# A change to a kernel

A Trainium2 kernel in Tile for eight cores. Each change is traced through the code before it is run; then its result is given, and at the end why.

## The reference

~~~python
import numpy as np
import jax
import jax.numpy as jnp
def _softmax(x, axis=-1):
    return jax.nn.softmax(x, axis=axis)
def _gelu(x):
    return jax.nn.gelu(x, approximate=True)
def _silu(x):
    return jax.nn.silu(x)
def _sigmoid(x):
    return jax.nn.sigmoid(x)
def _layernorm(x, axis=-1, eps=1e-05):
    m = jnp.mean(x, axis=axis, keepdims=True)
    v = jnp.var(x, axis=axis, keepdims=True)
    return (x - m) / jnp.sqrt(v + eps)
def _scatter_add(tgt, idx, src, axis=0):
    return tgt.at[idx].add(src)
def _segment_sum(src, seg, n):
    return jax.ops.segment_sum(src, seg, n)
kernel_name = 'mk_sandwich_d1_jaxref_r4_15874d'
def setup_float32(seed: int=0):
    np.random.seed(seed)
    _w = jnp.asarray
    def _L0_attn_setup():
        import jax, jax.numpy as jnp
        import numpy as np
        import math
        D_MODEL = 1024
        NUM_HEADS = 32
        NUM_KV_HEADS = 8
        HEAD_DIM = D_MODEL // NUM_HEADS
        GROUP = NUM_HEADS // NUM_KV_HEADS
        SEQ_LEN = 512
        BATCH = 2
        ROPE_THETA = 10000.0
        def apply_rope(x, start_pos=0):
            b, h, s, hd = x.shape
            inv_freq = 1.0 / ROPE_THETA ** (jnp.arange(0, hd, 2, dtype=jnp.float32) / hd)
            pos = jnp.arange(start_pos, start_pos + s, dtype=jnp.float32)
            ang = pos[:, None] * inv_freq[None, :]
            cos = jnp.cos(ang).astype(x.dtype)
            sin = jnp.sin(ang).astype(x.dtype)
            xr = x[..., 0::2]
            xi = x[..., 1::2]
            out_r = xr * cos - xi * sin
            out_i = xr * sin + xi * cos
            return jnp.stack([out_r, out_i], axis=-1).reshape(b, h, s, hd)
        key = jax.random.key(0)
        ks = jax.random.split(key, 5)
        qkv_dim = HEAD_DIM * (NUM_HEADS + 2 * NUM_KV_HEADS)
        scale = 1.0 / math.sqrt(D_MODEL)
        return {'x': jax.random.normal(ks[0], (BATCH, SEQ_LEN, D_MODEL), jnp.float32), 'w_qkv': jax.random.normal(ks[1], (qkv_dim, D_MODEL), jnp.float32) * scale, 'b_qkv': jax.random.normal(ks[2], (qkv_dim,), jnp.float32) * 0.01, 'w_o': jax.random.normal(ks[3], (D_MODEL, D_MODEL), jnp.float32) * scale, 'b_o': jax.random.normal(ks[4], (D_MODEL,), jnp.float32) * 0.01}
    _L0_attn_in = _L0_attn_setup()
    def _L0_ffn_setup():
        import jax, jax.numpy as jnp
        import numpy as np
        B, S, D_IN, D_OUT = (2, 512, 1024, 1024)
        E, K, R = (8, 2, 16)
        SCALING = 32.0 / 16.0
        key = jax.random.key(0)
        ks = jax.random.split(key, 6)
        x = jax.random.normal(ks[0], (B, S, D_IN), dtype=jnp.float32)
        gate_w = jax.random.normal(ks[1], (E, D_IN), dtype=jnp.float32) * 0.02
        base_w = jax.random.normal(ks[2], (D_OUT, D_IN), dtype=jnp.float32) * 0.02
        base_b = jax.random.normal(ks[3], (D_OUT,), dtype=jnp.float32) * 0.02
        lora_A = jax.random.normal(ks[4], (E, R, D_IN), dtype=jnp.float32) * 0.02
        lora_B = jax.random.normal(ks[5], (E, D_OUT, R), dtype=jnp.float32) * 0.02
        return {'x': x, 'gate_w': gate_w, 'base_w': base_w, 'base_b': base_b, 'lora_A': lora_A, 'lora_B': lora_B}
    _L0_ffn_in = _L0_ffn_setup()
    _d = {'L0_attn_x': _L0_attn_in['x'], 'L0_attn_w_qkv': _L0_attn_in['w_qkv'], 'L0_attn_b_qkv': _L0_attn_in['b_qkv'], 'L0_attn_w_o': _L0_attn_in['w_o'], 'L0_attn_b_o': _L0_attn_in['b_o'], 'L0_ffn_gate_w': _L0_ffn_in['gate_w'], 'L0_ffn_base_w': _L0_ffn_in['base_w'], 'L0_ffn_base_b': _L0_ffn_in['base_b'], 'L0_ffn_lora_A': _L0_ffn_in['lora_A'], 'L0_ffn_lora_B': _L0_ffn_in['lora_B']}
    _x0 = _d['L0_attn_x']
    _d['L0_attn_x'] = jax.random.normal(jax.random.fold_in(jax.random.key(0), 1), (4, 512, 1024), dtype=_x0.dtype)
    del _x0
    return _d
def reference_float32(L0_attn_x, L0_attn_w_qkv, L0_attn_b_qkv, L0_attn_w_o, L0_attn_b_o, L0_ffn_gate_w, L0_ffn_base_w, L0_ffn_base_b, L0_ffn_lora_A, L0_ffn_lora_B):
    def _L0_attn_ref(x, w_qkv, b_qkv, w_o, b_o):
        import jax, jax.numpy as jnp
        import numpy as np
        import math
        D_MODEL = 1024
        NUM_HEADS = 32
        NUM_KV_HEADS = 8
        HEAD_DIM = D_MODEL // NUM_HEADS
        GROUP = NUM_HEADS // NUM_KV_HEADS
        SEQ_LEN = 512
        BATCH = 2
        ROPE_THETA = 10000.0
        def apply_rope(x, start_pos=0):
            b, h, s, hd = x.shape
            inv_freq = 1.0 / ROPE_THETA ** (jnp.arange(0, hd, 2, dtype=jnp.float32) / hd)
            pos = jnp.arange(start_pos, start_pos + s, dtype=jnp.float32)
            ang = pos[:, None] * inv_freq[None, :]
            cos = jnp.cos(ang).astype(x.dtype)
            sin = jnp.sin(ang).astype(x.dtype)
            xr = x[..., 0::2]
            xi = x[..., 1::2]
            out_r = xr * cos - xi * sin
            out_i = xr * sin + xi * cos
            return jnp.stack([out_r, out_i], axis=-1).reshape(b, h, s, hd)
        bs, seq_len, d_model = x.shape
        qkv = x @ w_qkv.T + b_qkv
        q_dim = NUM_HEADS * HEAD_DIM
        kv_dim = NUM_KV_HEADS * HEAD_DIM
        q, k, v = jnp.split(qkv, [q_dim, q_dim + kv_dim], axis=-1)
        q = q.reshape(bs, seq_len, NUM_HEADS, HEAD_DIM).transpose(0, 2, 1, 3)
        k = k.reshape(bs, seq_len, NUM_KV_HEADS, HEAD_DIM).transpose(0, 2, 1, 3)
        v = v.reshape(bs, seq_len, NUM_KV_HEADS, HEAD_DIM).transpose(0, 2, 1, 3)
        q = apply_rope(q, 0)
        k = apply_rope(k, 0)
        k = jnp.repeat(k, GROUP, axis=1)
        v = jnp.repeat(v, GROUP, axis=1)
        scores = jnp.einsum('bhqd,bhkd->bhqk', q, k) / math.sqrt(HEAD_DIM)
        causal = jnp.tril(jnp.ones((seq_len, seq_len), dtype=bool))
        scores = jnp.where(causal[None, None, :, :], scores, jnp.float32(-1e+20))
        attn = jax.nn.softmax(scores, axis=-1)
        out = jnp.einsum('bhqk,bhkd->bhqd', attn, v)
        out = out.transpose(0, 2, 1, 3).reshape(bs, seq_len, d_model)
        return out @ w_o.T + b_o
    def _L0_ffn_ref(x, gate_w, base_w, base_b, lora_A, lora_B):
        import jax, jax.numpy as jnp
        import numpy as np
        B, S, D_IN, D_OUT = (2, 512, 1024, 1024)
        E, K, R = (8, 2, 16)
        SCALING = 32.0 / 16.0
        gate_logits = jnp.einsum('bsd,ed->bse', x, gate_w)
        weights, selected = jax.lax.top_k(gate_logits, K)
        weights = jax.nn.softmax(weights.astype(jnp.float32), axis=2).astype(x.dtype)
        result = jnp.einsum('bsd,od->bso', x, base_w) + base_b
        w_full = jnp.sum(jax.nn.one_hot(selected, E, dtype=x.dtype) * weights[..., None], axis=2)
        low = jnp.einsum('bsd,erd->ebsr', x, lora_A)
        lora_out = jnp.einsum('ebsr,eor,bse->bso', low, lora_B, w_full)
        result = result + SCALING * lora_out
        return result
    x = L0_attn_x
    x = x + _layernorm(_L0_attn_ref(_layernorm(x, axis=-1), L0_attn_w_qkv, L0_attn_b_qkv, L0_attn_w_o, L0_attn_b_o), axis=-1)
    x = x + _layernorm(_L0_ffn_ref(_layernorm(x, axis=-1), L0_ffn_gate_w, L0_ffn_base_w, L0_ffn_base_b, L0_ffn_lora_A, L0_ffn_lora_B), axis=-1)
    return x
_drawn_inputs = setup_float32
def setup_float32(seed=0):
    import zlib
    import numpy as np
    out = dict(_drawn_inputs(seed))
    spreads = {}
    factors = {'L0_ffn_base_b': 3.351}
    for name, (base, spread) in spreads.items():
        noise = np.random.default_rng([zlib.crc32(name.encode()), seed]).standard_normal(out[name].shape)
        drawn = base * np.exp(spread * noise) if base else spread * noise
        out[name] = jnp.asarray(drawn.astype(out[name].dtype))
    for name, factor in factors.items():
        out[name] = (out[name] * factor).astype(out[name].dtype)
    return out
def setup_inputs():
    return {k: jnp.asarray(v).astype(jnp.bfloat16) for k, v in setup_float32(0).items()}
def reference(**inputs):
    out = reference_float32(**{k: v.astype(jnp.float32) for k, v in inputs.items()})
    return jax.tree.map(lambda v: v.astype(jnp.bfloat16), out)
~~~

## The kernel

This version passes the check below. Parts that the changes do not touch are left out, as marked.

~~~python
import math
from contextlib import ExitStack
import ml_dtypes
import numpy as np
import concourse.bass as bass
import concourse.tile as tile
from concourse import mybir
from concourse.kernels.custom_comms.operand import DstId, remote_transfer
from concourse.libnrt import (
    PhysicalAddress,
    get_dma_mask_from_physical,
    logical_to_physical_core_id,
)
BF = mybir.dt.bfloat16
F32 = mybir.dt.float32
ACT = mybir.ActivationFunctionType
ALU = mybir.AluOpType
AX = mybir.AxisListType
GROUPS = [list(range(8))]
EPS = 1e-5
def input_shard_spec():
    return {
        "L0_attn_x": (("core_a", "core_b"), None, None),
        "L0_attn_w_o": (("core_a", "core_b", "hbm"), None),
        "L0_ffn_base_w": (("core_a", "core_b", "hbm"), None),
        "L0_ffn_lora_A": (("core_a", "core_b", "hbm"), None, None),
        "L0_ffn_lora_B": (None, ("core_a", "core_b", "hbm"), None),
    }
# ... lines 29 to 47 left out
C_ID, C_PERM, C_ONE, C_COS, C_SIN, C_BLK, C_END = np.cumsum(
    [0, 128, 128, 128, 512, 512, 4]
).tolist()
SAFE = 63.0
def kernel(tc, ins, outs):
# ... lines 53 to 72 left out
    ):
# ... lines 74 to 76 left out
        xs = ea.tile([128, 4, 1024], BF, name="xs")
        ct = sb.tile([128, C_END], BF, name="ct")
        wq = ea.tile([128, 6, 1024], BF, name="wq")
        wor = ea.tile([128, 1024], BF, name="wor")
        wbs = ea.tile([128, 1024], BF, name="wbs")
        las = ea.tile([16, 1024], BF, name="las")
        lbs = ea.tile([128, 8, 16], BF, name="lbs")
        gws = ea.tile([8, 1024], BF, name="gws")
        brq = ea.tile([1, 768], BF, name="brq")
        brow = ea.tile([1, 512], BF, name="brow")
        brows = sb.tile([128, 2, 1024], BF, name="brows")
        xo = sb.tile([128, 2, 1024], BF, name="xo")
        def load_x(t, eng):
            eng.dma_start(out=xs[:, t, :], in_=x[0, t * 128 : (t + 1) * 128, :])
        def load_q(g):
            rows = w_qkv[bass.ds(hs_sp * 512, 512), :]
            nc.sync.dma_start(
                out=wq[:, g, :],
                in_=rows.rearrange("(j g d) i -> g j d i", j=4, g=4)[g],
            )
        epst = sb.tile([128, 1], F32, name="epst")
        warm = ea.tile([128, 512], BF, name="warm")
        nc.gpsimd.memset(warm[:], 1.0)
        nc.gpsimd.memset(epst[:], EPS)
        minus = sb.tile([128, 128], BF, name="minus")
# ... lines 102 to 138 left out
        pack_o = ea.tile([128, 1024], BF, name="pack_o")
        pack_f = ea.tile([128, 1280], BF, name="pack_f")
        ag_o = sb.tile([128, 8, 1024], BF, name="ag_o")
        ag_f = sb.tile([128, 8, 1280], BF, name="ag_f")
        xa = sb.tile([128, 4, 256], BF, name="xa")
        senders = (1, 2, 4, 5, 3, 6, 7)
        gath = [
            sb.tile([128, 1024], BF, name=f"gath{t}_{r}")
# ... lines 147 to 159 left out
        s_xa, s_out = cc.sems[2], cc.sems[3:17]
        def mm(o, l, r, start=True, stop=True):
            nc.tensor.matmul(o, l, r, start=start, stop=stop, skip_group_check=True)
        def rsqrt(var, scl, name):
            rs = wk.tile([128, 2], F32, name="rs_" + name)
            nc.scalar.activation(
                out=rs[:, 0:1], in_=var, func=ACT.Ln, bias=epst[:], scale=scl
            )
            nc.scalar.activation(
                out=rs[:, 1:2], in_=rs[:, 0:1], func=ACT.Exp, scale=-0.5
            )
            return rs[:, 1:2]
        def ln_stats(halves, name):
            st = wk.tile([128, 2, 6], F32, name="st_" + name)
            for i, h in enumerate(halves):
                nc.vector.bn_stats(out=st[:, i, :], in_=h)
            mv = wk.tile([128, 2], F32, name="mv_" + name)
            nc.vector.bn_aggr(out=mv[:], in_=st[:].rearrange("p a b -> p (a b)"))
            return mv[:, 0:1], rsqrt(mv[:, 1:2], 1.0, name)
        kf = ea.tile([128, 512], BF, name="kf")
        wos = ea.tile([128, 2, 4, 128], BF, name="wos")
        iota = sb.tile([128, 8], F32, name="iota")
        xT = ea.tile([128, 8, 512], BF, name="xT")
        wqT = [ea.tile([128, 8, 128], BF, name=f"wqT{i}") for i in range(6)]
        vs = ea.tile([128, 4, 4, 33], BF, name="vs")
        bcol = sb.tile([128, 6], F32, name="bcol")
        qk = [ea.tile([128, 512], BF, name=f"qk{g}") for g in range(4)]
        sq = [ea.tile([128, 512], BF, name=f"sq{g}") for g in range(5)]
        cosT, sinT = ct[:, C_COS : C_COS + 512], ct[:, C_SIN : C_SIN + 512]
        def evac(eng, dst, src):
            if eng == "act":
                nc.scalar.copy(out=dst, in_=src)
            else:
                nc.vector.tensor_copy(out=dst, in_=src)
        def turn(src, dst, eng, tag="t"):
            pt = ps.tile(
                [128, 8, 128], BF, name="pt", tag=tag,
                bufs={"t": 2, "big": 3}.get(tag, 1),
            )
            for kt in range(8):
                nc.tensor.transpose(pt[:, kt, :], src(kt), ident)
            evac(eng, dst, pt[:])
        def turn_q(i, eng, tag="t"):
            turn(lambda kt: wq[:, i, kt * 128 : (kt + 1) * 128], wqT[i][:], eng, tag)
        xl, mr = {}, {}
        def stats1(t):
            mr[t] = ln_stats([xs[:, t, 0:512], xs[:, t, 512:1024]], "ln1")
        def half_stats1(t, h):
            if h == 0:
                mr[t] = wk.tile([128, 2, 6], F32, name="st_ln1")
            nc.vector.bn_stats(
                out=mr[t][:, h, :], in_=xs[:, t, h * 512 : (h + 1) * 512]
            )
            if h == 1:
                mv = wk.tile([128, 2], F32, name="mv_ln1")
                nc.vector.bn_aggr(out=mv[:], in_=mr[t][:].rearrange("p a b -> p (a b)"))
                mr[t] = mv[:, 0:1], rsqrt(mv[:, 1:2], 1.0, "ln1")
        def stats1_act(t):
            junk = wk.tile([128, 1024], BF, name="junk", bufs=1)
            acc = wk.tile([128, 3], F32, name="acc")
# ... lines 220 to 229 left out
        def norm1(t, negated=False):
            xl[t] = wk.tile([128, 1024], BF, name="xl")
            nc.vector.tensor_scalar(
                out=xl[t][:], in0=xs[:, t, :], scalar1=mr[t][0], scalar2=mr[t][1],
                op0=ALU.add if negated else ALU.subtract, op1=ALU.mult,
            )
        def turn_x(t, eng, tag="t"):
            turn(
                lambda kt: xl[t][:, kt * 128 : (kt + 1) * 128],
                xT[:, :, t * 128 : (t + 1) * 128], eng, tag,
            )
        def proj_mm(pq, g, h, first):
            hs = slice(h * 256, (h + 1) * 256)
            for kt in range(8):
                mm(pq[:, hs], wqT[g][:, kt, :], xT[:, kt, hs], first and kt == 0, kt == 7)
        def rope_in(pq, g, eng):
            qb = wk.tile([128, 512], BF, name="qb", bufs=3)
            if eng == "act":
                nc.scalar.activation(
                    out=qb[:], in_=pq, func=ACT.Identity, bias=bcol[:, g : g + 1]
                )
            else:
                nc.vector.tensor_scalar(
                    out=qb[:], in0=pq, scalar1=bcol[:, g : g + 1], scalar2=None,
                    op0=ALU.add,
                )
            return qb
        def rope_turn(qb):
            pr = ps.tile([128, 512], F32, name="pr", tag="t")
            mm(pr[:], ct[:, C_PERM : C_PERM + 128], qb[:])
            return pr
        def rope_cos(qb, eng):
            t1 = wk.tile([128, 512], BF, name="t1", bufs=3)
            eng.tensor_mul(out=t1[:], in0=qb[:], in1=cosT)
            return t1
        def rope_sin(pr):
            t2 = wk.tile([128, 512], BF, name="t2", bufs=3)
            nc.vector.tensor_mul(out=t2[:], in0=pr[:], in1=sinT)
            return t2
        def rope_sum(g, t1, t2):
            dst = kf if g == 4 else qk[g]
            nc.vector.tensor_add(out=dst[:], in0=t1[:], in1=t2[:])
        def square(g, qb, eng=nc.gpsimd):
            eng.tensor_mul(out=sq[g][:], in0=qb[:], in1=qb[:])
        wbc = ea.tile([128, 1024], BF, name="wbc")
        def centre():
            st = wk.tile([128, 2, 6], F32, name="st_b")
            for i in range(2):
                nc.vector.bn_stats(out=st[:, i, :], in_=wbs[:, i * 512 : (i + 1) * 512])
            mv = wk.tile([128, 2], F32, name="mv_b")
            nc.vector.bn_aggr(out=mv[:], in_=st[:].rearrange("p a b -> p (a b)"))
            nc.vector.tensor_scalar(
                out=wbc[:], in0=wbs[:], scalar1=mv[:, 0:1], scalar2=None,
                op0=ALU.subtract,
            )
        def big():
            return ps.tile([128, 512], F32, name="pqb", tag="big", bufs=3)[:]
# ... lines 287 to 291 left out
        ):
            hs_pe = nc.tensor.partition_id() % 2
            wz = ps.tile([128, 512], F32, name="wz", tag="t")
            for i in range(7):
                mm(wz[:], warm[:, 0:128], warm[:])
            nc.gpsimd.tensor_copy(
                out=brow[:].rearrange("p (g j d) -> p g j d", j=4, g=4),
                in_=brq[:, 0:512].rearrange("p (j g d) -> p g j d", j=4, g=4),
            )
            nc.gpsimd.memset(vs[:, :, :, 32], 1.0)
            nc.gpsimd.iota(
                iota[:], pattern=[[1, 8]], base=0, channel_multiplier=0,
                allow_small_or_imprecise_dtypes=True,
            )
            def idle(n):
                wz = ps.tile([128, 512], F32, name="wz", tag="t")
                for i in range(n):
                    mm(wz[:], warm[:, 0:128], warm[:])
            one = stats1_act(1)
            next(one)
            stats1(0)
            next(one, None)
            half_stats1(2, 0)
            norm1(0)
            half_stats1(2, 1)
            turn_x(0, "act")
            half_stats1(3, 0)
            norm1(1, True)
            half_stats1(3, 1)
            norm1(2)
            norm1(3)
            turn_q(4, "dve", "o0")
            turn_x(1, "act")
            turn_x(2, "act", "big")
            turn_q(0, "act", "o1")
            turn_x(3, "dve", "u")
            pb = ps.tile([128, 6], F32, name="pb", tag="t")
            one1 = ct[0:1, C_ONE : C_ONE + 1]
            pqk, pq0 = big(), [big(), big()]
            proj_mm(pqk, 4, 0, True)
            for g in range(4):
                mm(pb[:, g : g + 1], brow[:, g * 128 : (g + 1) * 128], one1)
            for i in range(2):
                mm(pb[:, 4 + i : 5 + i], brq[:, 512 + 128 * i : 640 + 128 * i], one1)
            nc.vector.tensor_copy(out=bcol[:], in_=pb[:])
            proj_mm(pqk, 4, 1, False)
            qbk = rope_in(pqk, 4, "act")
            t1k = rope_cos(qbk, nc.gpsimd)
            half = [slice(h * 256, (h + 1) * 256) for h in range(2)]
            qb0, t1q, t2q = (
                wk.tile([128, 512], BF, name=n, bufs=3) for n in ("qb", "t1", "t2")
            )
            def rope_half(h):
                nc.scalar.activation(
                    out=qb0[:, half[h]], in_=pq0[h][:, half[h]], func=ACT.Identity,
                    bias=bcol[:, 0:1],
                )
                yield
                nc.vector.tensor_mul(
                    out=t1q[:, half[h]], in0=qb0[:, half[h]], in1=cosT[:, half[h]]
                )
                pr = ps.tile([128, 512], F32, name="pr", tag="t")
                mm(pr[:, 0:256], ct[:, C_PERM : C_PERM + 128], qb0[:, half[h]])
                nc.vector.tensor_mul(
                    out=t2q[:, half[h]], in0=pr[:, 0:256], in1=sinT[:, half[h]]
                )
                nc.vector.tensor_add(
                    out=qk[0][:, half[h]], in0=t1q[:, half[h]], in1=t2q[:, half[h]]
                )
            proj_mm(pq0[0], 0, 0, True)
            prk = rope_turn(qbk)
            proj_mm(pq0[1], 0, 1, True)
            t2k = rope_sin(prk)
            ropes = [rope_half(h) for h in range(2)]
            for r in (0, 0, 1):
                next(ropes[r], None)
            turn_q(5, "act", "o0")
            rope_sum(4, t1k, t2k)
            next(ropes[1], None)
            square(4, qbk)
            square(0, qb0)
            turn_q(1, "act", "o1")
            turn_q(2, "dve", "u")
            turn_q(3, "dve")
            centre()
        def project(g, n):
            pq = ps.tile([128, 512], F32, name="pq", tag="u", bufs=1)
            for kt in range(8):
                mm(pq[:], wqT[g][:, kt, :], xT[:, kt, :], kt == 0, kt == 7)
                if kt % n == n - 1 and kt < 7:
                    yield
            qb = rope_in(pq[:], g, "act")
            yield
            t1 = rope_cos(qb, nc.vector)
            yield
            yield
            rope_sum(g, t1, rope_sin(rope_turn(qb)))
            square(g, qb, nc.vector)
        def packs():
            for a in range(2):
                nc.gpsimd.tensor_copy(
                    out=wos[:, a, :, :].rearrange("p g (j d) -> p g j d", j=4),
                    in_=wor[:, a * 512 : (a + 1) * 512].rearrange(
                        "p (j g d) -> p g j d", j=4, g=4
                    ),
                )
            turn(
                lambda i: wos[:, i // 4, i % 4, :],
                pack_o[:].rearrange("p (a b) -> p a b", a=8), "dve",
            )
            cc.remote_dma_broadcast_einops(
                ag_o[:], pack_o[:], remote_sem=s_ago, repeat="R p f -> S p R f"
            )
            yield
            yield
            turn(
                lambda kt: wbc[:, kt * 128 : (kt + 1) * 128],
                pack_f[:, 0:1024].rearrange("p (a b) -> p a b", a=8), "dve",
            )
            yield
            yield
            pt = ps.tile([128, 8, 128], BF, name="pt", tag="t")
            for kt in range(8):
                nc.tensor.transpose(
                    pt[:, 0, kt * 16 : (kt + 1) * 16],
                    las[:, kt * 128 : (kt + 1) * 128], ident[0:16, 0:16],
                )
                nc.tensor.transpose(
                    pt[:, 2, kt * 8 : (kt + 1) * 8],
                    gws[:, kt * 128 : (kt + 1) * 128], ident[0:8, 0:8],
                )
            nc.tensor.transpose(pt[:, 1, :], lbs[:].rearrange("p e r -> p (e r)"), ident)
            nc.vector.tensor_copy(
                out=pack_f[:, 1024:1280], in_=pt[:, 0:2, :].rearrange("p a b -> p (a b)")
            )
            nc.vector.tensor_copy(
                out=gT[:].rearrange("p a b -> p (a b)"), in_=pt[:, 2, 0:64]
            )
            cc.remote_dma_broadcast_einops(
                ag_f[:], pack_f[:], remote_sem=s_agf, repeat="R p f -> S p R f"
            )
            cc.wait_inc(s_ago, 16, acquire=[ag_o[:]])
            cc.wait_inc(s_agf, 16, acquire=[ag_f[:]])
        gT = sb.tile([128, 8, 8], BF, name="gT")
        nsum = sb.tile([128, 136], F32, name="nsum")
        aT = ea.tile([128, 2, 4, 256], BF, name="aT")
        def row_max(q, mT, mpad, cs):
            m32 = wk.tile([128, 4, 4], F32, name="m32", bufs=1)
            for qt in range(4):
                w = (qt + 1) * 128
                for j in range(4):
                    s = ps.tile([128, 512], F32, name="s", tag="t")
                    rows = slice(32 * j, 32 * j + 32)
                    mm(s[:, 0:w], q[rows, qt * 128 : w], kf[rows, 0:w])
                    junk = wk.tile([128, 512], BF, name="junk", bufs=1)
                    nc.vector.tensor_tensor_reduce(
                        out=junk[:, 0:w], in0=s[:, 0:w], in1=cs[:, 512 - w : 512],
                        scale=1.0, scalar=-3e38, op0=ALU.add, op1=ALU.max,
                        accum_out=m32[:, qt, j : j + 1],
                    )
            nc.gpsimd.tensor_copy(
                out=mpad[:].rearrange("p q (j r) -> p q j r", j=4)[:, :, :, 0],
                in_=m32[:],
            )
            pm = ps.tile([128, 512], BF, name="pm", tag="t")
            for qt in range(4):
                nc.tensor.transpose(
                    pm[:, qt * 128 : (qt + 1) * 128], mpad[:, qt, :], ident
                )
            nc.vector.tensor_copy(out=mT[:], in_=pm[:])
        def tiles_of(kts):
            return [(kt, 0 if kt < 3 else 256, kt * 128) for kt in kts]
        def scores(q, kts, j, mT=None, cs=None):
            rows = slice(32 * j, 32 * j + 32)
            pT = wk.tile([128, 512], BF, name="pT", bufs=8)
            if mT is None:
                st = ps.tile([128, 512], F32, name="st", tag="big", bufs=3)
            else:
                st = ps.tile([128, 512], F32, name="s1", tag="t")
            for kt, c0, q0 in tiles_of(kts):
                dst = st[:, c0 : c0 + 512 - q0]
                mm(dst, kf[rows, q0 : q0 + 128], q[rows, q0:512], True, mT is None)
                if mT is not None:
                    mm(
                        dst, cs[rows, 512 + 128 * j : 640 + 128 * j],
                        mT[rows, q0:512], False, True,
                    )
            w = 384 if len(kts) == 2 else 512 - q0
            nc.scalar.activation(
                out=pT[:, 0:w], in_=st[:, 0:w], func=ACT.Exp, scale=scale
            )
            n = len(kts)
            diag = pT[:].rearrange("p (a b) -> p a b", a=2)[:, 0:n, 0:128]
            nc.gpsimd.affine_select(
                out=diag, in_=diag, pattern=[[0, n], [1, 128]],
                compare_op=ALU.is_ge, fill=0.0, base=0, channel_multiplier=-1,
            )
            return pT
        def new_po():
            po = [ps.tile([128, 512], F32, name="po", tag=f"o{h}", bufs=1) for h in range(2)]
            return [t[:, 0:264].rearrange("p (t j e) -> p t j e", t=2, j=4) for t in po]
        def weigh(po, kts, j, pT):
            for kt, c0, q0 in tiles_of(kts):
                for qt in range(kt, 4):
                    c = c0 + qt * 128 - q0
                    mm(
                        po[qt // 2][:, qt % 2, j, 0:33], pT[:, c : c + 128],
                        vs[:, kt, j, :],
                        kt == 0 and j == 0 and qt % 2 == 0, kt == qt,
                    )
        def normalise(po, h):
            rz = wk.tile([128, 2, 4], F32, name="rz")
            am = wk.tile([128, 2, 4, 32], BF, name="am")
            nc.vector.reciprocal(out=rz[:], in_=po[h][:, :, :, 32])
            nc.vector.tensor_mul(
                out=am[:], in0=po[h][:, :, :, 0:32],
                in1=rz[:].unsqueeze(3).to_broadcast([128, 2, 4, 32]),
            )
            return am
        def flip(dst, am):
            pa = ps.tile([128, 2, 128], BF, name="pa", tag="t")
            for i in range(2):
                nc.tensor.transpose(
                    pa[:, i, :], am[:, i, :, :].rearrange("p j d -> p (j d)"), ident
                )
            nc.vector.tensor_scalar(
                out=dst, in0=pa[:].rearrange("p a b -> p (a b)"),
                scalar1=bcol[:, 5:6], scalar2=None, op0=ALU.add,
            )
        def check_norms():
            pn = ps.tile([128, 5, 4, 4], F32, name="pn", tag="u", bufs=1)
            for g in range(5):
                for t in range(4):
                    mm(
                        pn[:, g, t, :], sq[g][:, t * 128 : (t + 1) * 128],
                        ct[:, C_BLK : C_BLK + 4],
                    )
                yield
            n2 = sb.tile([128, 2], BF, name="n2")
            nc.vector.tensor_reduce(
                out=n2[:, 0:1], in_=pn[:, 0:4, :, :].rearrange("p a b c -> p (a b c)"),
                axis=AX.X, op=ALU.max,
            )
            nc.vector.tensor_reduce(
                out=n2[:, 1:2], in_=pn[:, 4, :, :].rearrange("p b c -> p (b c)"),
                axis=AX.X, op=ALU.max,
            )
            yield
            yield
            yield
            pn2 = ps.tile([1, 2, 128], BF, name="pn2", tag="t")
            for i in range(2):
                nc.tensor.transpose(pn2[:, i, :], n2[:, i : i + 1], ident)
            nm = sb.tile([1, 2], F32, name="nm")
            nc.vector.tensor_reduce(out=nm[:], in_=pn2[:], axis=AX.X, op=ALU.max)
            bound = sb.tile([1, 1], F32, name="bound")
            nc.vector.tensor_mul(out=bound[:], in0=nm[:, 0:1], in1=nm[:, 1:2])
            nc.vector.tensor_scalar(
                out=flag[:], in0=bound[:], scalar1=(SAFE / scale) ** 2, scalar2=None,
                op0=ALU.is_gt,
            )
        flag = sb.tile([1, 1], mybir.dt.int32, name="flag")
        def halves(tag):
            if tag == "o":
                return [
                    ps.tile([128, 512], F32, name="pbo", tag=f"o{n}", bufs=1)[:]
                    for n in range(2)
                ]
            return [
                ps.tile([128, 512], F32, name="pbig", tag="big", bufs=3)[:]
                for n in range(2)
            ]
        def wo_bias(py):
            for n in range(2):
                mm(py[n], ident, brows[:, 0, n * 512 : (n + 1) * 512], True, False)
        def wo_part(py, lhs, half, g, last, ns):
            for n in ns:
                mm(
                    py[n].rearrange("p (r o) -> p r o", r=4), lhs,
                    ag_o[:, 4 * n : 4 * n + 4, bass.ds((half * 4 + g) * 128, 128)],
                    False, last,
                )
        def wo_own(py, t, g):
            wo_part(
                py,
                aT[:, bass.ds(hs_pe, 1), g, t * 128 : (t + 1) * 128].rearrange(
                    "p a b -> p (a b)"
                ),
                hs_pe, g, False, (0, 1),
            )
        def wo_other(py, t, g, n):
            wo_part(py, xa[:, g, t * 128 : (t + 1) * 128], 1 - hs_pe, g, g == 3, (n,))
        key_tiles = ((0,), (1,), (2, 3))
        steps = [(g, kts, j) for g in range(4) for kts in key_tiles for j in range(4)]
        def chain(*gens):
            for g in gens:
                yield from g
                yield
        extra = chain(
            project(1, 2), project(2, 2), packs(), project(3, 2), check_norms()
        )
        with tc.manual_schedule(
            engines={mybir.EngineType.PE, mybir.EngineType.DVE}
        ):
            pTs, pos, flips = {}, {}, []
            def step_scores(i):
                g, kts, j = steps[i]
                return scores(qk[g][:], kts, j)
            ahead, per_g = 2, len(steps) // 4
            lags = {}
            for i in range(len(steps)):
                lags.setdefault(i + max(1, 3 - i % per_g // 2), []).append(i)
            for i in range(ahead):
                pTs[i] = step_scores(i)
            pv = ps.tile([128, 4, 128], F32, name="pv", tag="o0", bufs=1)
            for t in range(4):
                for kt in range(8):
                    mm(
                        pv[:, t, :], xT[:, kt, t * 128 : (t + 1) * 128],
                        wqT[5][:, kt, :], t == 0 and kt == 0, kt == 7,
                    )
            nc.vector.tensor_copy(
                out=vs[:, :, :, 0:32], in_=pv[:].rearrange("p t (j d) -> p t j d", j=4)
            )
            def weigh_step(i):
                g, kts, j = steps[i]
                if g not in pos:
                    pos[g] = new_po()
                weigh(pos[g], kts, j, pTs.pop(i))
                if j == 3 and kts[0]:
                    h = kts[0] - 1
                    flips.append((i + 5, aT[:, h, g, :], normalise(pos[g], h)))
            for i in range(len(steps)):
                for k in (i + ahead, i + ahead + 1):
                    if i % 2 == 0 and k < len(steps):
                        pTs[k] = step_scores(k)
                if i == len(steps) - 2:
                    unsafe = nc.values_load(flag[:], min_val=0, max_val=1)
                for s in lags.pop(i, ()):
                    weigh_step(s)
                next(extra, None)
                while flips and flips[0][0] <= i:
                    flip(*flips.pop(0)[1:])
            for _ in extra:
                pass
            assert len(flips) == 1
            flip(*flips.pop()[1:])
            py0 = halves("big")
            wo_bias(py0)
            weigh_step(len(steps) - 1)
            assert not pTs and len(flips) == 1
            early_g = (0, 1, 2)
            wo_own(py0, 0, 0)
            pn = ps.tile([128, 136], F32, name="pn", tag="t")
            def column_sums(kts):
                for kt in kts:
                    mm(pn[:, 128:136], minus[:], gT[:, kt, :], kt == 0, kt == 7)
                    mm(
                        pn[:, 0:128].rearrange("p (e r) -> p e r", e=8), minus[:],
                        ag_f[:, :, 1024 + kt * 16 : 1024 + kt * 16 + 16], False, kt == 7,
                    )
            column_sums(range(2))
            flip(*flips[0][1:])
            column_sums(range(2, 8))
            nc.vector.tensor_copy(out=nsum[:], in_=pn[:])
            wo_own(py0, 0, 1)
            wo_own(py0, 0, 2)
        with tc.If(unsafe > 0):
            cs = ea.tile([128, 1024], BF, name="cs")
            nc.sync.dma_start(out=cs[:], in_=ctab[:, C_END:])
            mT = ea.tile([128, 512], BF, name="mT")
            mpad = ea.tile([128, 4, 128], BF, name="mpad")
            nc.gpsimd.memset(mpad[:], 0.0)
            qg = ea.tile([128, 512], BF, name="qg")
            ag = ea.tile([128, 2, 256], BF, name="ag")
            qa = ea.tile([128, 4, 512], BF, name="qa")
            for g in range(4):
                nc.vector.tensor_copy(out=qa[:, g, :], in_=qk[g][:])
            with tc.For_i(0, 4, 1) as g:
                nc.vector.tensor_copy(
                    out=qg[:], in_=qa[:, bass.ds(g, 1), :].rearrange("p a b -> p (a b)")
                )
                row_max(qg, mT, mpad, cs)
                po = new_po()
                for kts in key_tiles:
                    for j in range(4):
                        weigh(po, kts, j, scores(qg, kts, j, mT, cs))
                for h in range(2):
                    flip(ag[:, h, :], normalise(po, h))
                nc.vector.tensor_copy(
                    out=aT[:, :, bass.ds(g, 1), :].rearrange("p h a b -> p h (a b)"),
                    in_=ag[:],
                )
            wo_bias(py0)
            for g in early_g:
                wo_own(py0, 0, g)
        for arm in tc.SwitchCoreId([mybir.EngineType.Pool], n=128):
            rank = arm.logical % 8
            base = arm.logical - rank
            dst = logical_to_physical_core_id(
                base + (rank ^ 1), arm.node_id_4, trn_type="TRN2"
            )
            pa = PhysicalAddress.from_phys(dst)
            free = get_dma_mask_from_physical(arm.pa.phys, dst)
            engines = [e for e in range(16) if free >> e & 1]
            cc.remote_dma_fused(
                [
                    remote_transfer(
                        dst_ids=[DstId(rid=pa.rid, pnc=pa.pnc)],
                        dma_engine_mask=sum(1 << e for e in engines[8 * i : 8 * i + 8]),
                        remote_sem=s_xa.sem,
                        src=aT[:, ~rank & 1, 2 * i : 2 * i + 2, :].rearrange(
                            "p a b -> p (a b)"
                        ),
                        dst=xa[:, 2 * i : 2 * i + 2, :].rearrange("p a b -> p (a b)"),
                    )
                    for i in range(2)
                ]
            )
        cc.wait_inc(s_xa, 16, acquire=[xa[:]])
        def store(ob, t):
            cols = [slice(n * 512, (n + 1) * 512) for n in range(2)]
            for arm in tc.SwitchCoreId(
                [mybir.EngineType.Pool, mybir.EngineType.SP], n=128
            ):
                rank = arm.logical % 8
                phys = [
                    logical_to_physical_core_id(
                        arm.logical - rank + r, arm.node_id_4, trn_type="TRN2"
                    )
                    for r in range(8)
                ]
                masks = [get_dma_mask_from_physical(p, phys[0]) for p in phys]
                if rank:
                    pa = PhysicalAddress.from_phys(phys[0])
                    k = len(senders) * t + senders.index(rank)
                    for n in (1, 0) if rank in (1, 2, 4) else (0, 1):
                        cc.remote_dma_fused(
                            [
                                remote_transfer(
                                    dst_ids=[DstId(rid=pa.rid, pnc=pa.pnc)],
                                    dma_engine_mask=masks[rank],
                                    remote_sem=s_out[k].sem,
                                    src=ob[n][:],
                                    dst=gath[k][:, cols[n]],
                                )
                            ]
                        )
                else:
                    for n in (1, 0):
                        nc.sync.dma_start(
                            out=of[t * 128 : (t + 1) * 128, cols[n]], in_=ob[n][:]
                        )
                    for i, r in enumerate(senders):
                        k = len(senders) * t + i
                        cc.wait_inc(
                            s_out[k], 2 * bin(masks[r]).count("1"), acquire=[gath[k][:]]
                        )
                        row = r * 256 + t * 128
                        nc.sync.dma_start(out=of[row : row + 128, :], in_=gath[k][:])
        pys = [py0, None]
        c = [{}, {}]
        def rstd_of(var, bias, name):
            rs = wk.tile([128, 2], F32, name="rs_" + name)
            nc.scalar.activation(out=rs[:, 0:1], in_=var, func=ACT.Ln, bias=bias)
            nc.scalar.activation(
                out=rs[:, 1:2], in_=rs[:, 0:1], func=ACT.Exp, scale=-0.5
            )
            return rs
        def stats(parts, name):
            st = wk.tile([128, 2, 6], F32, name="st_" + name)
            for i, h in enumerate(parts):
                nc.vector.bn_stats(out=st[:, i, :], in_=h)
            mv = wk.tile([128, 2], F32, name="mv_" + name)
            nc.vector.bn_aggr(out=mv[:], in_=st[:].rearrange("p a b -> p (a b)"))
            return mv
        def stats_y(t):
            c[t]["mv1"] = stats(pys[t], "lny")
            c[t]["rs1"] = rstd_of(c[t]["mv1"][:, 1:2], epst[:], "lny")
        def residual(t, n):
            if n == 0:
                c[t]["x1"] = wk.tile([128, 1024], BF, name="x1")
            ns = slice(n * 512, (n + 1) * 512)
            if t or n:
                yb = wk.tile([128, 512], BF, name="yb")
                nc.scalar.mul(out=yb[:], in_=pys[t][n], mul=c[t]["rs1"][:, 1:2])
                nc.vector.tensor_add(out=c[t]["x1"][:, ns], in0=yb[:], in1=xo[:, t, ns])
            else:
                nc.vector.scalar_tensor_tensor(
                    out=c[t]["x1"][:, ns], in0=pys[t][n], scalar=c[t]["rs1"][:, 1:2],
                    in1=xo[:, t, ns], op0=ALU.mult, op1=ALU.add,
                )
        def shifted(t):
            x1p = c[t]["x1p"] = wk.tile([128, 1024], BF, name="x1p")
            nc.gpsimd.tensor_scalar(
                out=x1p[:], in0=c[t]["x1"][:], scalar1=c[t]["ps1"][:], scalar2=None,
                op0=ALU.add,
            )
        def turn_x1(t, ns=(0, 1)):
            if 0 in ns:
                c[t]["x2T"] = [
                    wk.tile([128, 4, 128], BF, name=f"x2T{n}") for n in range(2)
                ]
            x2T = c[t]["x2T"]
            for n in ns:
                pt = ps.tile([128, 4, 128], BF, name="pt", tag="t")
                for i in range(4):
                    kt = 4 * n + i
                    nc.tensor.transpose(
                        pt[:, i, :], c[t]["x1"][:, kt * 128 : (kt + 1) * 128], ident
                    )
                nc.scalar.copy(out=x2T[n][:], in_=pt[:])
        def x2(t, kt):
            return c[t]["x2T"][kt // 4][:, kt % 4, :]
        def small(shape, dt, name):
            return ps.tile(shape, dt, name=name, tag="t")
        def small_mm(t):
            pl = c[t]["pl"] = small([128, 136], F32, "pl")
            for kt in range(8):
                mm(pl[:, 128:136], x2(t, kt), gT[:, kt, :], kt == 0, kt == 7)
                mm(
                    pl[:, 0:128].rearrange("p (e r) -> p e r", e=8), x2(t, kt),
                    ag_f[:, :, 1024 + kt * 16 : 1024 + kt * 16 + 16], False, kt == 7,
                )
        def stats_x(t):
            x1 = c[t]["x1"]
            mv = c[t]["mv2"] = stats([x1[:, 0:512], x1[:, 512:1024]], "ln2")
            rs = c[t]["rs2"] = rstd_of(mv[:, 1:2], epst[:], "ln2")
            sd = wk.tile([128, 1], F32, name="sd")
            nc.scalar.activation(out=sd[:], in_=rs[:, 0:1], func=ACT.Exp, scale=0.5)
            dg = c[t]["dg"] = wk.tile([128, 128], BF, name="dg")
            nc.scalar.mul(out=dg[:], in_=ident, mul=sd[:])
            e2 = c[t]["e2"] = wk.tile([128, 1], F32, name="e2")
            nc.vector.tensor_scalar(
                out=e2[:], in0=mv[:, 1:2], scalar1=EPS, scalar2=EPS,
                op0=ALU.add, op1=ALU.mult,
            )
            ps1 = c[t]["ps1"] = wk.tile([128, 1], F32, name="ps1")
            nc.vector.tensor_scalar(
# ... lines 831 to 833 left out
        def route(t):
            pc = wk.tile([128, 136], F32, name="pc")
            nc.vector.scalar_tensor_tensor(
                out=pc[:], in0=nsum[:], scalar=c[t]["mv2"][:, 0:1], in1=c[t]["pl"][:],
                op0=ALU.mult, op1=ALU.add,
            )
            lg = pc[:, 128:136]
            mx = wk.tile([128, 8], F32, name="mx")
            nc.vector.max(out=mx[:], in_=lg)
            c[t]["route"] = pc, mx
        def weights(t):
            pc, mx = c[t]["route"]
            lg = pc[:, 128:136]
            gsc = wk.tile([128, 4], F32, name="gsc")
# ... lines 848 to 852 left out
            ix = wk.tile([128, 8], mybir.dt.uint32, name="ix")
            nc.vector.max_index(out=ix[:], in_max=mx[:], in_values=lg)
            ixf = wk.tile([128, 2], F32, name="ixf")
            nc.vector.tensor_copy(out=ixf[:], in_=ix[:, 0:2])
            c[t]["route"] = pc, gsc, ixf
        def mix(t):
# ... lines 859 to 863 left out
            wf = wk.tile([128, 2, 8], F32, name="wf")
# ... lines 865 to 873 left out
            hs = c[t]["hs"] = wk.tile([128, 8, 16], BF, name="hs")
# ... lines 875 to 880 left out
        def base_mm(t, n, kts=range(8)):
            if "pf" not in c[t]:
                c[t]["pf"] = halves("o") if t else [
                    ps.tile([128, 512], F32, name="pf", tag=tag, bufs=bufs)[:]
# ... lines 885 to 888 left out
            for kt in kts:
                mm(
                    o3, x2(t, kt),
                    ag_f[:, 4 * n : 4 * n + 4, kt * 128 : (kt + 1) * 128], kt == 0, False,
                )
        def turn_h(t):
            ph = small([128, 128], BF, "ph")
            nc.tensor.transpose(ph[:], c[t]["hs"][:].rearrange("p e r -> p (e r)"), ident)
            hT = c[t]["hT"] = wk.tile([128, 128], BF, name="hT")
            nc.scalar.copy(out=hT[:], in_=ph[:])
        def bias_mm(t, n):
            mm(
                c[t]["pf"][n], c[t]["dg"][:],
                brows[:, 1, n * 512 : (n + 1) * 512], False, False,
            )
        def lora_mm(t, n):
            mm(
                c[t]["pf"][n].rearrange("p (r o) -> p r o", r=4), c[t]["hT"][:],
                ag_f[:, 4 * n : 4 * n + 4, 1152:1280], False, True,
            )
        def stats_f(t):
            mv = stats(c[t]["pf"], "lnf")
            rs = c[t]["rsf"] = rstd_of(mv[:, 1:2], c[t]["e2"][:], "lnf")
            c[t]["mvf"] = mv
            if t:
                pc1 = c[t]["pc1"] = wk.tile([128, 512], BF, name="pc1")
                nc.vector.tensor_scalar(
                    out=pc1[:], in0=c[t]["pf"][1], scalar1=mv[:, 0:1], scalar2=None,
                    op0=ALU.subtract,
                )
        def last(t):
            pf, x1p, rs, mv = (c[t][i] for i in ("pf", "x1p", "rsf", "mvf"))
            on = wk.tile([128, 2, 512], BF, name="on")
            ob = [wk.tile([128, 512], BF, name=f"ob{n}") for n in range(2)]
            k = wk.tile([128, 1], F32, name="k")
# ... lines 924 to 931 left out
            if t:
# ... lines 933 to 935 left out
                )
            else:
                nc.vector.scalar_tensor_tensor(
                    out=on[:, 1, :], in0=pf[1], scalar=rs[:, 1:2],
# ... lines 940 to 1016 left out
~~~

## The check

Each version is built for the chip and then run in the instruction-level simulator with its race detector on. The run must end, and the outputs must be finite and agree with the reference within bounds. A version can fail by a data race, a semaphore race, a deadlock, NaN or inf, wrong values, a read of memory that it has not written, or a refusal by the build. The simulator fills memory that was never written with NaN and refuses most reads of bytes that still belong to an earlier tile. Tile gives a tile its slot at its first write; tiles of one tag take their slots in the order in which the code first writes them, while other ready work may be reordered; a deadlock over slots is found when the kernel is built.

## Change 1, to the kernel above

~~~diff
--- before.py
+++ after.py
@@ -489,7 +489,12 @@
             return pT
         def new_po():
             po = [ps.tile([128, 512], F32, name="po", tag=f"o{h}", bufs=1) for h in range(2)]
+            spare.append(po[1][:, 264:512])
             return [t[:, 0:264].rearrange("p (t j e) -> p t j e", t=2, j=4) for t in po]
+        spare = []
+        def busy_pe(n):
+            for _ in range(n if spare else 0):
+                mm(spare[-1], warm[:, 0:128], warm[:, 0:248])
         def weigh(po, kts, j, pT):
             for kt, c0, q0 in tiles_of(kts):
                 for qt in range(kt, 4):
@@ -620,6 +625,8 @@
                 weigh(pos[g], kts, j, pTs.pop(i))
                 if j == 3 and kts[0]:
                     h = kts[0] - 1
+                    if h:
+                        spare.clear()
                     flips.append((i + 5, aT[:, h, g, :], normalise(pos[g], h)))
             for i in range(len(steps)):
                 for k in (i + ahead, i + ahead + 1):
@@ -627,6 +634,7 @@
                         pTs[k] = step_scores(k)
                 if i == len(steps) - 2:
                     unsafe = nc.values_load(flag[:], min_val=0, max_val=1)
+                busy_pe(2 if i >= 24 else 1)
                 for s in lags.pop(i, ()):
                     weigh_step(s)
                 next(extra, None)
~~~

### Trace

1. The diff, hunk by hunk.
   - Hunk 1: `new_po` appends `po[1][:, 264:512]` (tag `o1`, F32, 248 columns) to a new list `spare`. `busy_pe(n)` issues `mm(spare[-1], warm[:, 0:128], warm[:, 0:248])`.
   - Hunk 2: `weigh_step` clears `spare` before the `h == 1` `normalise`.
   - Hunk 3: the step loop calls `busy_pe`, one matmul per trip, two from trip 24, before the lagged `weigh_step` calls.
   - No semaphore, pool tag or tile size changes.

2. Operands. `warm` is `[128, 512]` BF, filled by `nc.gpsimd.memset(warm[:], 1.0)` and already used by `wz`. The output has 128 partitions by 248 F32 columns, from column 264 to 511. The tile is 512 × 4 = 2048 bytes, one whole bank, so the write stays inside one bank and beside the used columns 0:264. The operands are legal.

3. When is `spare` non-empty? The lag rule is `i + max(1, 3 - i % per_g // 2)` with `per_g` = 12. Steps 0 and 1 give 3 and 4; step 2 gives 4; steps 3 and 4 give 5; step 5 gives 6; step 8 gives 9; step 11 gives 12. Trip 3 calls `busy_pe` with an empty list, so nothing is issued, and then `weigh_step(0)` runs `new_po`. Trips 4 to 12 each issue one matmul. At trip 12 `weigh_step(11)` has kts `(2, 3)` and j = 3, so h = 1 and the list is cleared. Group 1 starts at step 12, trip 15. For group 3, step 36 - 1 = 35 is weighed after the loop, and trip 35 still has its filler.

4. Can the filler be the first write of the slot, or come after its release? `new_po` is followed in the same call by `weigh`, which writes `po[1]` for qt 2 and 3 at kt = 0. The filler comes a trip later, and the clear precedes the last `normalise`. The slot belongs to the same live tile throughout, so no tag order changes here.

5. Does the filler collide with a reader of the bank? The `h == 0` `normalise` reads `po[0]`, a different bank. `po[1]` is read only by the `h == 1` `normalise`, after the list has been emptied. Tile orders the accesses of that tile between PE and DVE in any case. That question closes.

6. What flags does the filler carry? `def mm(o, l, r, start=True, stop=True)` and the call passes neither, so each filler starts a group. The Trainium skill's PSUM page says such a first matmul clears the written-bits over the whole 2 KiB bank in every quadrant written, whichever columns it writes; only bits are cleared, data stay. The filler has 128 output partitions, so all four quadrants of bank `o1` lose their bits, including columns 0:264.

7. Is an accumulation open there at that moment? In `weigh` the start flag is `kt == 0 and j == 0 and qt % 2 == 0`; every later matmul relies on the bits. Group 0, by hand:
   - Trip 3, step 0: kt = 0, j = 0 writes qt 2 (start) and qt 3 in `po[1]`.
   - Trip 4: filler clears the bits, then steps 1 and 2 write j = 1 and j = 2 into clear columns, which overwrites as intended.
   - Trip 5: filler clears again. Step 3 writes j = 3, then step 4 (kt = 1, j = 0) targets qt 2 and 3 of j = 0, whose bits are clear, with start False. It overwrites the kt = 0 sums instead of adding.
   - Trip 9: filler clears, then step 8 (kts 2 and 3, j = 0) overwrites the kt = 1 sums for qt 2 at kt = 2, and for qt 3 at kt = 2. The kt = 3 matmul of qt 3 follows in the same call and does add.

8. What reaches the output? For query rows 256 to 511, keys 0 to 255 vanish from both the values and the column-32 denominator. The result is a finite softmax over keys 256 and up only. Groups 1 to 3 repeat this. PE runs under `manual_schedule` in code order, so the order is fixed. `skip_group_check=True` turns off the group check.

9. Could the `tc.If(unsafe > 0)` arm recompute it? It needs a norm product above (63/scale)². With normalised inputs and weights scaled by 1/32, squared head norms are some tens, far below that, so the arm should be skipped.

10. Weighing. Half the query rows average over the wrong key set, and the layernorm after attention keeps that error at order one. Nothing is left unwritten and the denominators stay positive, so finite wrong values are forecast, on every schedule.

Verdict before the run: it gives wrong values (chance of passing: 3 in 100).

### Result

The version gave wrong values.

~~~text
AssertionError: relative error 5.635585e-01 > 2e-2
assert 0.5635584844024067 < 0.02
~~~

## Trying a fix

Steps 6 and 7 found it: the default start=True of the `busy_pe` matmul clears the bits under open sums in `po[1]`. The message's relative error 0.5635584844024067, against the bound 0.02, fits the lost keys of step 8. The filler must write without the start flag.

~~~diff
--- before.py
+++ after.py
@@ -495,5 +495,5 @@
         def busy_pe(n):
             for _ in range(n if spare else 0):
-                mm(spare[-1], warm[:, 0:128], warm[:, 0:248])
+                mm(spare[-1], warm[:, 0:128], warm[:, 0:248], False, False)
         def weigh(po, kts, j, pT):
             for kt, c0, q0 in tiles_of(kts):
~~~

The first `weigh` of each group still clears the whole bank, so the first filler overwrites columns 264:512 and later ones add there. Columns 0:264 keep their bits. At most 18 fillers per group reach 18 × 128 = 2304, finite and never read. The filler's group is never closed, but `skip_group_check=True` covers it and the next user of `o1` starts afresh. No space is added, so a pass is likely. Chance of passing: 93 in 100.

The patched version passed the check.

The run confirms that fillers without the start flag leave the check passing; it does not test the two flags apart, and the patched version was not run on a chip. The patch cures the fault and gives up nothing of the change: every filler remains. The second `False`, for `stop`, is not needed by the rule, since the skill's PSUM page says that the last-matmul flag has no observable effect.

## Why change 1 failed

The case turns on a rule from the Trainium skill's PSUM page: a matmul with the start flag clears the written-bits of its whole bank in the quadrants that it writes, so disjoint columns give no protection. Before the change each group put one start into `po[1]`, on its first matmul, ahead of every sum.

A chip would be harmed too: the same page says that one group's clear gives another group wrong numbers without an error.

The trace in hindsight. Steps 6 and 7 decided it. Recounted, trips 3, 4, 5, 9 and 12 hold.

Step 3 is false in "step 36 - 1 = 35 is weighed after the loop, and trip 35 still has its filler". There are 4 × 3 × 4 = 48 steps. Group 3 is steps 36 to 47; step 47 is keyed to trip 48, so it is the one weighed after the loop, and trip 47 still issues its two fillers. Trip 35 does issue fillers, but they are group 2's, and step 35 is weighed at trip 36, inside the loop. The cause is unaffected.

Step 9 estimated the norms ("some tens") while the line defining `scale` is left out. The wrong output fits the recomputing arm not having run.

To carry over. When filler matmuls are put into unused columns of a PSUM bank with an open accumulation, check their start flag: on trn2 a start clears the written-bits of the whole bank in the quadrants written, so later adds become overwrites.
